# A change to a kernel

A Trainium2 kernel in raw Bass. Each change is traced through the code before it is run; then its result is given, and at the end why.

## The inputs

From the reference program:

~~~python
kernel_name = 'mk_hybrid_d1_jaxref_r4_8c7cec'
~~~

The reference program's inputs, by name, type and shape:

~~~text
L0_attn_a_x: float32 [4, 1024, 256]
L0_attn_a_Wd_q_w: float32 [256, 128]
L0_attn_a_Wd_q_b: float32 [128]
L0_attn_a_Wu_q_w: float32 [128, 256]
L0_attn_a_Wu_q_b: float32 [256]
L0_attn_a_Wq_r_w: float32 [128, 256]
L0_attn_a_Wq_r_b: float32 [256]
L0_attn_a_Wk_r_w: float32 [256, 256]
L0_attn_a_Wk_r_b: float32 [256]
L0_attn_a_Wd_kv_w: float32 [256, 128]
L0_attn_a_Wd_kv_b: float32 [128]
L0_attn_a_Wu_k_w: float32 [128, 256]
L0_attn_a_Wu_k_b: float32 [256]
L0_attn_a_Wu_v_w: float32 [128, 256]
L0_attn_a_Wu_v_b: float32 [256]
L0_attn_a_Wo_w: float32 [256, 256]
L0_attn_a_Wo_b: float32 [256]
L0_attn_b_W_x: float32 [256, 256]
L0_attn_b_W_z: float32 [256, 256]
L0_attn_b_W_params: float32 [96, 256]
L0_attn_b_conv_w: float32 [256, 1, 4]
L0_attn_b_W_dt: float32 [256, 64]
L0_attn_b_b_dt: float32 [256]
L0_attn_b_A_log: float32 [256, 16]
L0_attn_b_D_param: float32 [256]
L0_attn_b_W_out: float32 [256, 256]
L0_ffn_W_fc: float32 [1024, 256]
L0_ffn_W_proj: float32 [256, 1024]
~~~

## The kernel

This version passes the check below. Parts that the changes do not touch are left out, as marked.

~~~python
import numpy as np
from contextlib import ExitStack
import concourse.bass as bass
from concourse import mybir
F32 = mybir.dt.float32
BF16 = mybir.dt.bfloat16
I32 = mybir.dt.int32
ALU = mybir.AluOpType
ACT = mybir.ActivationFunctionType
AX_X = mybir.AxisListType.X
P = 128
B, S, D = 4, 1024, 256
T = B * S
TW = 512
NT = T // TW
TPB = S // TW
DC = D // P
H = 16
HD = D // H
# ... lines 20 to 26 left out
NS = 16
TAPS = 4
# ... lines 29 to 32 left out
SROWS = len(Q_PARTS) * HD
MROWS = SROWS + 3
# ... lines 35 to 57 left out
def by_itself(eng, waited):
    eng.sem_inc(waited, 1)
class Mem:
    def __init__(self, nc, ctx):
        self.nc, self.ctx = nc, ctx
    def sb(self, name, shape, dt=F32):
        return self.ctx.enter_context(self.nc.sbuf_tensor(name, shape, dt))
    def bank(self, name):
        return self.ctx.enter_context(self.nc.psum_tensor(name, [P, TW], F32))
    def sem(self, name):
        return self.ctx.enter_context(self.nc.semaphore(name))
def project(nc, io, xT, vT, split_scr, q_stack, k_stack):
    CHUNKS = 2 * DC
    with ExitStack() as ctx:
# ... lines 72 to 89 left out
        xn = m.sb("xn", [P, 2, DC, TW])
# ... lines 91 to 94 left out
        parts = m.sb("parts", [P, CHUNKS, 3, TW], BF16)
# ... lines 96 to 98 left out
        ident_in, consts_in = m.sem("ident_in"), m.sem("consts_in")
# ... lines 100 to 167 left out
        def _(pe):
# ... lines 169 to 171 left out
            def turn(b, half):
                t = b * 2 + half
                pe.wait_ge(x_in[half], b * 16 + 16)
                for c in range(DC):
                    pe.wait_ge(x_kept, t * DC + c + 1)
                    for j in range(TW // P):
                        mm = nc.tensor.transpose(tr_bank[c][:, j * P:(j + 1) * P],
                                                 xin[:, half, j, c * P:(c + 1) * P], ident[:])
                    mm.then_inc(transposed, 1)
            def mean(b, half):
                t = b * 2 + half
                pe.wait_ge(x_kept, t * DC + 2 * DC)
                pe.wait_ge(centred, t * DC + DC)
                for c in range(DC):
                    mm = nc.tensor.matmul(mean_bank[:], mean_w[:], xT[:, c, bass.ds(t * TW, TW)],
                                          start=(c == 0), stop=(c == DC - 1))
                mm.then_inc(mean_ready, 1)
            def var(b, half):
                t = b * 2 + half
                pe.wait_ge(squared, t * DC + DC)
                pe.wait_ge(rs_step, t * 3 + 1)
                for c in range(DC):
                    mm = nc.tensor.matmul(var_bank[:], mean_w[:], sq[:, c], start=(c == 0), stop=(c == DC - 1))
                mm.then_inc(var_ready, 1)
            def project_unit(t, half, u):
# ... lines 197 to 204 left out
                side, c, kind = 1 - (u - 2) // 3 % 2, (u - 2) // 6, (1, 2, 0)[(u - 2) % 3]
                if u == 4:
                    pe.wait_ge(latent_kept, t * 2 + 2)
                bank = proj[u % 4]
                if u < 2:
                    products = [(bank[:], (wdq, wdkv)[u][:, k], xn[:, half, k]) for k in range(DC)]
                elif u >= 14:
                    for j in range(2):
                        tok = slice((2 * (u - 14) + j) * P, (2 * (u - 14) + j + 1) * P)
                        mm = nc.tensor.matmul(bank[:, j * D:(j + 1) * D], ct[:, 1, tok], wv[:], start=True, stop=True)
# ... lines 215 to 224 left out
                for k, (to, w, x) in enumerate(products):
                    mm = nc.tensor.matmul(to, w, x, start=(k == 0), stop=(k == len(products) - 1))
                mm.then_inc(proj_ready, 1)
            def tile(b, half, with_next):
                t = b * 2 + half
                pe.wait_ge(normed, t * DC + DC)
                for u in range(UNITS):
                    project_unit(t, half, u)
                    if with_next and u == 1:
                        turn(*following(b, half))
                    if with_next and u == 2:
                        mean(*following(b, half))
                    if with_next and u == 5:
                        var(*following(b, half))
# ... lines 239 to 244 left out
        def _(act):
# ... lines 246 to 266 left out
            def high(t, u):
                act.wait_ge(summed, t * CHUNKS + u + 3)
                act.wait_ge(parts_out[u], t * 16 + 16)
                nc.scalar.activation(parts[:, u, 0], full[:, u], ACT.Copy).then_inc(high_kept, 1)
            def middle(t, u):
                act.wait_ge(rest_ready, t * CHUNKS + u + 1)
                nc.scalar.activation(parts[:, u, 1], rest[:, u], ACT.Copy).then_inc(mid_kept, 1)
            def tile(b, half, with_next):
                t = b * 2 + half
                for u in range(2):
                    act.wait_ge(proj_ready, t * UNITS + u + 1)
                    nc.scalar.activation(ct[:, u], proj[u][:], ACT.Identity, bias=bcol[:, u:u + 1])\
                        .then_inc(latent_kept, 1)
                if with_next:
                    keep_x(*following(b, half))
                    square(*following(b, half))
                high(t, 0)
                if with_next:
                    guess(*following(b, half))
                high(t, 1)
                middle(t, 0)
                high(t, 2)
                middle(t, 1)
                high(t, 3)
                middle(t, 2)
                middle(t, 3)
# ... lines 293 to 295 left out
            act.wait_ge(consts_in, CONSTS)
            tiles(act, tile)
        @block.vector
        def _(dve):
            nc.vector.sem_inc(centred, DC)
            nc.vector.sem_inc(rs_step, 1)
            nc.vector.sem_inc(rotated, 2)
            nc.vector.sem_inc(v_kept, 2)
            nc.vector.sem_inc(summed, 2)
            nc.vector.sem_inc(low_kept, CHUNKS)
            def centre(b, half):
                t = b * 2 + half
                dve.wait_ge(mean_ready, t + 1)
                for c in range(DC):
                    nc.vector.tensor_tensor(xc[:, c], xT[:, c, bass.ds(t * TW, TW)], mean_bank[:], ALU.subtract)\
                        .then_inc(centred, 1)
            def finish(b, half):
# ... lines 313 to 323 left out
                for c in range(DC):
                    nc.vector.tensor_tensor(xn[:, half, c], xc[:, c], rs[:, 1], ALU.mult).then_inc(normed, 1)
            def rotate(t, half, u):
# ... lines 327 to 342 left out
                nc.vector.tensor_tensor(full[:, u], r[:, 2], r[:, 1], ALU.add).then_inc(summed, 1)
            def leave_rest(t, u):
                dve.wait_ge(high_kept, t * CHUNKS + u + 1)
                dve.wait_ge(low_kept, t * CHUNKS + u + 1)
                nc.vector.tensor_tensor(rest[:, u], full[:, u], parts[:, u, 0], ALU.subtract).then_inc(rest_ready, 1)
            def low(t, u):
                dve.wait_ge(mid_kept, t * CHUNKS + u + 1)
                nc.vector.tensor_tensor(parts[:, u, 2], rest[:, u], parts[:, u, 1], ALU.subtract).then_inc(low_kept, 1)
# ... lines 351 to 357 left out
            def tile(b, half, with_next):
                t = b * 2 + half
                if with_next:
                    centre(*following(b, half))
                rotate(t, half, 0)
                rotate(t, half, 1)
                leave_rest(t, 0)
                if with_next:
                    finish(*following(b, half))
                rotate(t, half, 2)
                leave_rest(t, 1)
                low(t, 0)
                rotate(t, half, 3)
                leave_rest(t, 2)
                low(t, 1)
                keep_v(b, half, t, 0)
                keep_v(b, half, t, 1)
                leave_rest(t, 3)
                low(t, 2)
                low(t, 3)
            centre(0, 0)
            finish(0, 0)
            dve.wait_ge(consts_in, CONSTS)
            tiles(dve, tile)
def load_stack(eng, split_scr, q, k, g, done):
    heads = split_scr.rearrange("a (h n) s t -> (a h) n s t", h=2)
    q_in, k_in = (heads[bass.ds(g + side * B * NG, 1)].rearrange("a (j i) s t -> (a i) j s t", i=HD) for side in range(2))
    for n in range(len(Q_PARTS)):
        rows = slice(n * HD, (n + 1) * HD)
# ... lines 387 to 393 stand in the diff
    STEPS = 2 * QT
    MB = 3
    TURN_NOW, TURN_NEXT = 2, 10
    with ExitStack() as ctx:
        m = Mem(nc, ctx)
        qs = [q_stack] + [m.sb(f"qs{i}", [P, 2, G, TW], BF16) for i in (1, 2)]
        ks = [k_stack] + [m.sb(f"ks{i}", [P, G, S], BF16) for i in (1, 2)]
        vg = [m.sb(f"vg{i}", [P, QT, G, 2 * HD]) for i in range(3)]
        ident = m.sb("ident_a", [P, P])
        probs = m.sb("probs", [P, 2, G, TW])
        mx = m.sb("mx", [P, 2, HU])
        row_max = m.sb("row_max", [P, 2, HU // 2])
        neg_max = m.sb("neg_max", [HU // 2, 2, P])
# ... lines 407 to 412 stand in the diff
        ident_in, ones_set, v_set = m.sem("ident_in"), m.sem("ones_set"), m.sem("v_set")
        stack_in = [m.sem(f"stack_in{i}") for i in range(3)]
        max_ready, reduced, row_max_ready = m.sem("max_ready"), m.sem("reduced"), m.sem("row_max_ready")
        turned, neg_ready, neg_split = m.sem("turned"), m.sem("neg_ready"), m.sem("neg_split")
        max_rows_in = [m.sem(f"max_rows_in{i}") for i in range(2)]
# ... lines 418 to 423 stand in the diff
            return max_bank[(r + 1 + 4 * (s + 1)) % MB]
        def groups(eng, body):
            with eng.Fori(0, (NGT - 1) // 3) as it:
                for r in range(3):
                    body(it * 3 + r, r, it, True)
            body(NGT - 1, (NGT - 1) % 3, (NGT - 1) // 3, False)
        @block.sync
        def _(sp):
            for h in range(2):
                sp.sem_inc(max_rows_in[h], 16)
                sp.sem_inc(o_out[h], 16)
            def load(g, r):
                load_stack(sp, split_scr, qs[r], ks[r], g, stack_in[r])
            def max_rows(g, r, h):
                sp.wait_ge(neg_split, g * 8 + 4 * h + 12)
                for part in range(3):
                    sp.dma_start(qs[r][SROWS + part:SROWS + part + 1, h], neg_parts[:, h, part, :]).then_inc(max_rows_in[h], 16)
            def o_to_dram(g, h):
# ... lines 442 to 447 stand in the diff
                    sp.wait_ge(scores_ready, g * 2 * STEPS + 1)
# ... lines 449 to 454 stand in the diff
            sp.sem_inc(stack_in[0], STACK_LOAD)
            load(1, 1)
            max_rows(0, 0, 0)
            with sp.Fori(0, (NGT - 4) // 3) as it:
                for r in range(3):
                    body(it * 3 + r, r)
            for g in range((NGT - 4) // 3 * 3, NGT):
# ... lines 462 to 467 stand in the diff
            for i in range(3):
                nc.gpsimd.memset(ks[i][SROWS:MROWS], 1.0).then_inc(ones_set, 1)
                pool.wait_ge(ones_set, 2 * i + 1)
                nc.gpsimd.memset(vg[i][:, :, :, HD:], 1.0).then_inc(ones_set, 1)
                pool.wait_ge(ones_set, 2 * i + 2)
            def v_of(g, r):
                pool.wait_ge(pv_done, g * STEPS + STEPS)
                by_itself(pool, pool_waited)
                nc.gpsimd.tensor_copy(vg[r][:, :, :, 0:HD], vT[:, bass.ds(g, 1), :, :]
                                      .rearrange("p a k (j i) -> p (a k) j i", i=HD)).then_inc(v_set, 1)
            def split(g, h):
# ... lines 479 to 481 left out
                by_itself(pool, pool_waited)
                nc.gpsimd.tensor_copy(neg_parts[:, h, 0], neg_max[:, h]).then_inc(neg_split, 1)
                pool.wait_ge(neg_split, n + 1)
                nc.gpsimd.tensor_tensor(neg_rest[:, h], neg_max[:, h], neg_parts[:, h, 0], ALU.subtract)\
                    .then_inc(neg_split, 1)
                pool.wait_ge(neg_split, n + 2)
                by_itself(pool, pool_waited)
                nc.gpsimd.tensor_copy(neg_parts[:, h, 1], neg_rest[:, h]).then_inc(neg_split, 1)
                pool.wait_ge(neg_split, n + 3)
                nc.gpsimd.tensor_tensor(neg_parts[:, h, 2], neg_rest[:, h], neg_parts[:, h, 1], ALU.subtract)\
# ... lines 492 to 502 left out
        def _(pe):
            pe.sem_inc(scores_ready, 1)
            pe.sem_inc(pv_done, 3 * STEPS)
# ... lines 506 to 511 left out
            def turn(g, h, bank):
                pe.wait_ge(row_max_ready, g * 2 + h + 1)
                nc.tensor.transpose(bank[0:HU // 2, 0:P], row_max[:, h], ident[:]).then_inc(turned, 1)
            def scores(g, r, s, pair):
                pe.wait_ge(probs_ready, g * 2 * STEPS + 2 * s + pair + 1)
                qh, kt = s // QT, s % QT
                for j in (2 * pair, 2 * pair + 1):
                    mm = nc.tensor.matmul(score_bank[pair][:, j % 2], ks[r][0:MROWS, j, kt * P:(kt + 1) * P],
                                          qs[r][0:MROWS, qh, j, :], start=True, stop=True)
                mm.then_inc(scores_ready, 1)
# ... lines 522 to 547 left out
            def pv(g, r, s):
# ... lines 549 to 554 left out
                for j in range(G):
                    mm = nc.tensor.matmul(o_bank[32 * j:32 * j + 32, :], vg[r][:, kt, j], probs[:, s % 2, j],
                                          start=(kt == 0), stop=(kt == QT - 1))
                mm.then_inc(pv_done, 1)
            pe.wait_ge(stack_in[0], STACK_LOAD)
            for n in range(HU):
# ... lines 561 to 563 left out
                for kh in range(2):
                    mm = nc.tensor.matmul(score_bank[n % 2][:, kh], qs[0][0:SROWS, half, j, qt * P:(qt + 1) * P],
                                          ks[0][0:SROWS, j, kh * TW:(kh + 1) * TW], start=True, stop=True)
                mm.then_inc(max_ready, 2)
# ... lines 568 to 575 left out
        def _(act):
            act.sem_inc(probs_ready, 2)
# ... lines 578 to 586 left out
        def _(dve):
            dve.sem_inc(reduced, MB)
            dve.sem_inc(o_kept, 2)
# ... lines 590 to 597 left out
            def negate(g, h, bank):
                dve.wait_ge(turned, g * 2 + h + 1)
                dve.wait_ge(neg_split, g * 8 + 4 * h + 4)
                nc.vector.tensor_scalar(neg_max[:, h], bank[0:HU // 2, 0:P], -1.0, None, ALU.mult)\
                    .then_inc(neg_ready, 1)
            def keep_o(g, qh):
                dve.wait_ge(pv_done, g * STEPS + (3 * STEPS + (qh + 1) * QT))
                dve.wait_ge(o_out[qh], g * 16 + 16)
                nc.vector.tensor_copy(o_sb[:, qh], o_bank[:]).then_inc(o_kept, 1)
            def body(g, r, it, with_next):
                for s in range(STEPS):
                    for i in range(4):
                        if i == 3 and s == TURN_NOW:
                            negate(g, 1, turn_bank(r, s))
                        if i == 3 and s == TURN_NEXT and with_next:
                            negate(g + 1, 0, turn_bank(r, s))
                        if i == 3 and s == 0 and r > 0:
                            keep_o(g - 1, 1)
                        if i == 3 and s == QT:
# ... lines 617 to 622 stand in the diff
                    both_halves(g + 1, 1)
                if r == 2 or not with_next:
                    keep_o(g, 1)
            for n in range(HU):
                half, i = n // (HU // 2), n % (HU // 2)
                dve.wait_ge(max_ready, 2 * n + 2)
                nc.vector.tensor_reduce(row_max[:, half, i:i + 1], score_bank[n % 2][:].rearrange("p a t -> p (a t)"),
                                        AX_X, ALU.max).then_inc(reduced, 2)
                if i == HU // 2 - 1:
                    dve.wait_ge(reduced, 2 * n + 2 + MB)
                    nc.vector.sem_inc(row_max_ready, 1)
# ... lines 634 to 636 left out
class Norm:
    def __init__(self, m, xT, xn_at, tag, done=0):
        self.xT, self.xn_at, self.done = xT, xn_at, done
# ... lines 640 to 642 left out
        self.mean_bank, self.var_bank = m.bank("mean_bank" + tag), m.bank("var_bank" + tag)
        self.set, self.mean_ready, self.centred, self.squared, self.var_ready, self.guessed, self.stepped, self.normed = (
            m.sem(n + tag) for n in ("norm_set", "mean_ready", "centred", "squared", "var_ready", "guessed",
                                     "stepped", "normed"))
    def tile(self, c, t, at):
        return self.xT[:, c, bass.ds((t if at is None else at) * TW, TW)]
    def start_pool(self, nc):
        nc.gpsimd.memset(self.mean_w[:], 1.0 / D).then_inc(self.set, 1)
        nc.gpsimd.memset(self.eps_col[:], EPS).then_inc(self.set, 1)
    def start_pe(self, nc, pe):
        pe.sem_inc(self.var_ready, 1 + self.done)
        if self.done:
            pe.sem_inc(self.mean_ready, self.done)
        pe.wait_ge(self.set, 2)
    def start_dve(self, nc, dve):
        dve.sem_inc(self.centred, DC + self.done * DC)
        dve.sem_inc(self.stepped, 1 + self.done * 3)
        dve.sem_inc(self.normed, DC + self.done * DC)
    def start_act(self, nc, act):
        if self.done:
            act.sem_inc(self.squared, self.done * DC)
            act.sem_inc(self.guessed, self.done * 2)
        act.wait_ge(self.set, 2)
    def mean(self, nc, pe, t, at=None):
        pe.wait_ge(self.centred, t * DC + DC)
        for c in range(DC):
            mm = nc.tensor.matmul(self.mean_bank[:], self.mean_w[:], self.tile(c, t, at), start=(c == 0), stop=(c == DC - 1))
        mm.then_inc(self.mean_ready, 1)
    def centre(self, nc, dve, t, at=None):
        dve.wait_ge(self.mean_ready, t + 1)
        dve.wait_ge(self.normed, t * DC + DC)
        for c in range(DC):
            nc.vector.tensor_tensor(self.xc[:, c], self.tile(c, t, at), self.mean_bank[:], ALU.subtract)\
                .then_inc(self.centred, 1)
# ... lines 677 to 681 left out
    def var(self, nc, pe, t):
        pe.wait_ge(self.squared, t * DC + DC)
        pe.wait_ge(self.stepped, t * 3 + 1)
        for c in range(DC):
            mm = nc.tensor.matmul(self.var_bank[:], self.mean_w[:], self.sq[:, c], start=(c == 0), stop=(c == DC - 1))
        mm.then_inc(self.var_ready, 1)
# ... lines 688 to 693 left out
    def finish(self, nc, dve, t, xn_at=None):
        rs = self.rs
        dve.wait_ge(self.guessed, t * 2 + 2)
        nc.vector.scalar_tensor_tensor(rs[:, 1], self.var_bank[:], EPS, rs[:, 0], ALU.add, ALU.mult)\
            .then_inc(self.stepped, 1)
        dve.wait_ge(self.stepped, t * 3 + 2)
        nc.vector.scalar_tensor_tensor(rs[:, 1], rs[:, 1], -0.5, rs[:, 0], ALU.mult, ALU.mult)\
            .then_inc(self.stepped, 1)
        dve.wait_ge(self.stepped, t * 3 + 3)
        nc.vector.scalar_tensor_tensor(rs[:, 1], rs[:, 1], 1.5, rs[:, 0], ALU.add, ALU.mult).then_inc(self.stepped, 1)
# ... lines 704 to 813 stand in the diff
    return wfc, wpr, xn, [(wfc[:], io["W_fcT"].rearrange("(c p) f -> p c f", p=P)),
                          (wpr[:], io["W_projT"].rearrange("(f p) d -> p f d", p=P))]
def feed_forward(nc, io, xT, tag, given=None, out=None, xn_scan=None, more_loads=()):
    BANKS = 4
    MEAN, VAR, TURN = 2, 5, (5, 7)
    with ExitStack() as ctx:
        m = Mem(nc, ctx)
        wfc, wpr, xn, loads = given or feed_weights(m, io, tag)
# ... lines 822 to 824 left out
        if out is not None:
            ident = m.sb("ident" + tag, [P, P])
            made = m.sb("made" + tag, [P, DC, TW])
            x_out = m.sb("x_out" + tag, [P, TW // P, D])
            ident_in, turned, x_kept, sent = (m.sem(n + tag) for n in ("ident_in", "turned", "x_kept", "sent"))
            out_tiles = out.rearrange("b (i j p) d -> (b i) p j d", j=TW // P, p=P)
        norm = Norm(m, xT, lambda c, t: xn[:, c, bass.ds(t * TW, TW)], tag, done=0 if given is None else 1)
        hid_bank = [m.bank(f"hid_bank{i}" + tag) for i in range(BANKS)]
        y_bank = [m.bank(f"y_bank{c}" + tag) for c in range(DC)]
        turn_bank = norm.mean_bank
        more_in = m.sem("more_in" + tag)
        weights_in, hid_ready, relu_ready, hid_kept, y_ready, fired, x_new = (
            m.sem(n + tag) for n in ("weights_in", "hid_ready", "relu_ready", "hid_kept", "y_ready", "fired", "x_new"))
        block = ctx.enter_context(nc.Block())
        def at_of(t):
            return 0 if isinstance(t, int) and t == NT - 1 else None
        def tiles(eng, tile):
            if out is None:
                with eng.Fori(0, NT - 1) as t:
# ... lines 844 to 851 left out
        def _(sp):
            if given is None:
                for dst, src in loads:
                    sp.dma_start(dst, src).then_inc(weights_in, 16)
            for dst, src in more_loads:
                sp.dma_start(dst, src).then_inc(more_in, 16)
            if more_loads:
                sp.wait_ge(more_in, 16 * len(more_loads))
            if out is not None:
                sp.sem_inc(sent, 16)
                sp.dma_start(ident[:], io["ident"]).then_inc(ident_in, 16)
                with sp.Fori(0, NT) as t:
                    sp.wait_ge(x_kept, t * 2 + 3)
                    sp.dma_start(out_tiles[bass.ds(t, 1)].rearrange("a p j d -> (a p) j d"), x_out[:]).then_inc(sent, 16)
                sp.wait_ge(sent, 16 * NT + 16)
# ... lines 867 to 870 left out
        def _(pe):
# ... lines 872 to 878 left out
            def project(t, f):
                pe.wait_ge(hid_kept, t * FC + f + 1 + BANKS)
                for c in range(DC):
                    if f == 0:
                        pe.wait_ge(x_new, t * DC + c + 1)
                    mm = nc.tensor.matmul(y_bank[c][:], wpr[:, f, c * P:(c + 1) * P], hid[:, f],
                                          start=(f == 0), stop=(f == FC - 1))
                    if f == FC - 1:
                        mm.then_inc(y_ready, 1)
            def turn(t, pair):
                pe.wait_ge(x_new, t * DC + 2 * DC)
                pe.wait_ge(x_kept, t * 2 + pair + 1)
                for j in range(2):
                    for c in range(DC):
                        mm = nc.tensor.transpose(turn_bank[:, (j * DC + c) * P:(j * DC + c + 1) * P],
                                                 made[:, c, (2 * pair + j) * P:(2 * pair + j + 1) * P], ident[:])
                mm.then_inc(turned, 1)
            def tile(t, with_last, with_next):
                pe.wait_ge(norm.normed, t * DC + 2 * DC)
                for f in range(FC):
                    pe.wait_ge(hid_kept, t * FC + f + 1)
                    for c in range(DC):
                        mm = nc.tensor.matmul(hid_bank[f % BANKS][:], wfc[:, c, f * P:(f + 1) * P],
                                              xn[:, c, bass.ds(t * TW, TW)], start=(c == 0), stop=(c == DC - 1))
                    mm.then_inc(hid_ready, 1)
                    if f == MEAN and with_next:
                        if with_last:
                            pe.wait_ge(x_kept, t * 2 - 1)
                        norm.mean(nc, pe, t + 1, at_of(t))
                    if f == VAR and with_next:
                        norm.var(nc, pe, t + 1)
                    if f >= 3:
                        project(t, f - 3)
                    if f in TURN and with_last:
                        if with_next:
                            pe.wait_ge(norm.centred, t * DC + 3 * DC)
                        turn(t - 1, TURN.index(f))
                for f in range(FC - 3, FC):
                    if f == FC - 1 and at_of(t) == 0 and with_next:
                        norm.mean(nc, pe, NT + 1, 1)
                    project(t, f)
                if at_of(t) == 0 and with_next:
                    norm.var(nc, pe, NT + 1)
# ... lines 922 to 926 left out
        def _(act):
            norm.start_act(nc, act)
            if out is not None:
                act.sem_inc(x_kept, 1)
# ... lines 931 to 933 left out
            def keep_turned(t, pair):
                act.wait_ge(sent, t * 16 + 16)
                act.wait_ge(turned, t * 2 + pair + 1)
                nc.scalar.activation(x_out[:, 2 * pair:2 * pair + 2], turn_bank[:].rearrange("p (j d) -> p j d", j=2),
                                     ACT.Copy).then_inc(x_kept, 1)
            def tile(t, with_last, with_next):
                for f in range(FC):
                    act.wait_ge(hid_ready, t * FC + f + 1)
                    act.wait_ge(hid_kept, t * FC + f + BANKS - 1)
                    nc.scalar.activation(relu[:, f % 2], hid_bank[f % BANKS][:], ACT.Relu).then_inc(relu_ready, 1)
                    if f == MEAN + 1 and with_next:
                        norm.square(nc, act, t + 1)
                    if f == VAR + 1 and with_next:
                        norm.guess(nc, act, t + 1)
                    if f in TURN and with_last:
                        keep_turned(t - 1, TURN.index(f))
                if at_of(t) == 0 and with_next:
                    norm.square(nc, act, NT + 1)
                    norm.guess(nc, act, NT + 1)
# ... lines 953 to 964 left out
            def tile(t, with_last, with_next):
                for f in range(FC):
                    dve.wait_ge(relu_ready, t * FC + f + 1)
                    nc.vector.scalar_tensor_tensor(hid[:, f], hid_bank[f % BANKS][:], 0.0, relu[:, f % 2],
                                                   ALU.max, ALU.mult).then_inc(hid_kept, 1)
                    if f == MEAN and with_next:
                        norm.centre(nc, dve, t + 1, at_of(t))
                for_scan = at_of(t) == 0 and with_next
                if with_next:
                    norm.finish(nc, dve, t + 1, (lambda c, t: scan_tokens(c, 0)) if for_scan else None)
                if for_scan:
                    norm.centre(nc, dve, NT + 1, 1)
                n = t * DC * LIF_STEPS
                for k in range(LIF_STEPS):
                    for c in range(DC):
                        if k == 0:
                            dve.wait_ge(y_ready, t * DC + c + 1)
                            nc.vector.tensor_scalar(count[:, c], y_bank[c][:], THETA[0], None, ALU.is_gt)\
                                .then_inc(fired, 1)
                        else:
                            dve.wait_ge(fired, n + DC * (k - 1) + c + 1)
                            nc.vector.scalar_tensor_tensor(count[:, c], y_bank[c][:], THETA[k], count[:, c],
                                                           ALU.is_gt, ALU.add).then_inc(fired, 1)
                if with_last:
                    dve.wait_ge(turned, t * 2)
                for c in range(DC):
                    dve.wait_ge(fired, n + DC * (LIF_STEPS - 1) + c + 1)
                    x = xT[:, c, bass.ds(t * TW, TW)]
                    nc.vector.scalar_tensor_tensor(x if out is None else made[:, c], count[:, c], 1.0 / LIF_STEPS, x,
                                                   ALU.mult, ALU.add).then_inc(x_new, 1)
                if for_scan:
                    norm.finish(nc, dve, NT + 1, lambda c, t: scan_tokens(c, 1))
# ... lines 997 to 1010 left out
def scan(nc, io, xT, xn, w, bc_scr):
    RING = 6
    BC = 6
    D_UNIT = 8
    with ExitStack() as ctx:
# ... lines 1016 to 1047 left out
        (decays, inputs, scaled, scanned, state_kept, weighted, summed, gated, out_made, x_new) = (
            m.sem(n + "_s") for n in ("decays", "inputs", "scaled", "scanned", "state_kept", "weighted", "summed",
                                      "gated", "out_made", "x_new"))
# ... lines 1051 to 1110 left out
        def _(pe):
            def product(bank, pairs, done):
                for k, (to, x) in enumerate(pairs):
                    mm = nc.tensor.matmul(bank, to, x, start=(k == 0), stop=(k == len(pairs) - 1))
                mm.then_inc(done, 1)
            def mean(t):
                pe.wait_ge(soft_made, DC * t)
                product(w0[:], [(mean_w[:], x_of(t, c)) for c in range(DC)], mean_ready)
            def var(t):
                pe.wait_ge(squared, DC * (t - TPB) + DC)
                if t > TPB:
                    pe.wait_ge(x_new, DC * (t - 2))
                else:
                    pe.wait_ge(z_kept, DC * t)
                product(w1[:], [(mean_w[:], sq[:, c]) for c in range(DC)], var_ready)
# ... lines 1126 to 1131 left out
            def u_taps(t, f, taps):
# ... lines 1133 to 1137 left out
                for tap in taps:
                    for c in range(DC):
                        mm = nc.tensor.matmul(w1[:], wtap[:, tap, c, f * P:(f + 1) * P], xn[:, c, at(t, TAPS - 1 - tap)],
# ... lines 1141 to 1165 left out
            def unit_sum(g):
# ... lines 1167 to 1170 left out
                for f in range(DC):
                    mm = nc.tensor.matmul(y_bank[f][:], rec_diag[:, f * NS + n], ring[:, g % RING, f],
# ... lines 1173 to 1348 left out
        def _(dve):
            def centre(t):
                k = t - TPB
                dve.wait_ge(mean_ready, k + 1)
                if k:
                    dve.wait_ge(squared, DC * k)
                for c in range(DC):
                    nc.vector.tensor_tensor(xc[:, c], x_of(t, c), w0[:], ALU.subtract).then_inc(centred, 1)
# ... lines 1357 to 1369 left out
            def soft(t, f):
# ... lines 1371 to 1374 left out
                nc.vector.tensor_tensor(w0[:], w0[:], log_part[:, f], ALU.add).then_inc(soft_step, 1)
# ... lines 1376 to 1378 left out
                nc.vector.tensor_tensor(dt[:, t % 2, f], w0[:], relu_part[:, f], ALU.add).then_inc(soft_made, 1)
            def gate(t):
# ... lines 1381 to 1384 left out
                for f in range(DC):
                    nc.vector.tensor_tensor(gy[:, f], y_bank[f][:], sz[:, t % 2, f], ALU.mult).then_inc(gated, 1)
            def add(t, c, bank):
                dve.wait_ge(out_made, DC * t + c + 1)
                nc.vector.tensor_tensor(x_of(t, c), bank[:], x_of(t, c), ALU.add).then_inc(x_new, 1)
            def scale(g, f, with_small):
# ... lines 1391 to 1394 left out
                if with_small:
# ... lines 1396 to 1402 left out
                    nc.vector.tensor_tensor(x, x, small_part[:], ALU.add).then_inc(scaled, 1)
                else:
                    nc.vector.scalar_tensor_tensor(x, a, 1.0, x, ALU.subtract, ALU.mult).then_inc(scaled, 1)
# ... lines 1406 to 1413 left out
            for tap in range(TAPS):
                nc.vector.tensor_tensor(wtap[:, tap], wtap[:, tap], wx[:], ALU.mult).then_inc(taps_set, 1)
            for c in range(DC):
                nc.vector.tensor_scalar(d_diag[:, c], ident[:], d_par[:, c:c + 1], None, ALU.mult).then_inc(taps_set, 1)
            dve.wait_ge(exp_a, 1)
            nc.vector.tensor_scalar(a_col, a_den, -1.0, None, ALU.mult).then_inc(decay_set, 1)
# ... lines 1420 to 1422 left out
            nc.vector.tensor_scalar(not_small, is_small, -1.0, 1.0, ALU.mult, ALU.add).then_inc(decay_set, 1)
            dve.wait_ge(decay_set, 3)
            nc.vector.scalar_tensor_tensor(a_den, a_col, 1e-10, not_small, ALU.add, ALU.mult).then_inc(decay_set, 1)
            dve.wait_ge(decay_set, 4)
            nc.vector.tensor_tensor(a_den, a_den, is_small, ALU.add).then_inc(decay_set, 1)
            dve.wait_ge(decay_set, 5)
            nc.vector.reciprocal(a_rec, a_den).then_inc(decay_set, 1)
            nc.vector.tensor_copy(neg_a, is_small).then_inc(decay_set, 1)
            dve.wait_ge(decay_set, 7)
            nc.vector.tensor_reduce(small_any[:], neg_a.rearrange("p c n -> p (c n)"), AX_X, ALU.add).then_inc(decay_set, 1)
# ... lines 1433 to 1469 left out
            add(NT - 1, 1, w1)
def lay_out(v):
    a = {k: np.asarray(x) for k, x in v.items()}
    def pairs_swapped(w):
        return w.reshape(*w.shape[:-1], D // 2, 2)[..., ::-1].reshape(w.shape)
# ... lines 1475 to 1480 left out
    theta = np.float32(10000.0) ** (np.float32(-2.0) * np.arange(D // 2, dtype=np.float32)) / np.float32(D // 2)
    angle = np.arange(S, dtype=np.float32)[:, None] * theta.astype(np.float32)[None, :]
    cos, sin = np.cos(angle), np.sin(angle)
    out = {
        "x": at("x"), "ident": np.eye(P, dtype=np.float32),
        "cos": np.repeat(cos.T, 2, axis=0), "sin": np.stack([-sin.T, sin.T], 1).reshape(D, S),
# ... lines 1487 to 1489 left out
        "bv": np.broadcast_to(at("Wu_v_b"), (P, D)), "bcol_attn": bcol,
        "Wo": at("Wo_w"), "bo": cols(at("Wo_b")),
        "head_of": np.repeat(np.eye(H, dtype=np.float32), HD, axis=1),
        "W_fcT": a["L0_ffn_W_fc"].T, "W_projT": a["L0_ffn_W_proj"].T,
        "W_xT": mb("W_x").T, "W_zT": mb("W_z").T, "W_paramsT": mb("W_params").T, "W_dtT": mb("W_dt").T,
        "W_outT": mb("W_out").T, "conv": mb("conv_w").reshape(D, TAPS).T, "b_dt": cols(mb("b_dt")),
        "D_param": cols(mb("D_param")), "A_log": mb("A_log"),
    }
    return {k: np.ascontiguousarray(x) for k, x in out.items()}
# ... lines 1499 to 1521 stand in the diff
def kernel(**inputs):
    import concourse.bacc as bacc
    from concourse.bass_utils import run_bass_kernel_spmd as run
    nc = bacc.Bacc("TRN2", target_bir_lowering=False, num_devices=1)
    arrays = {f"in_{name}_dram": a for name, a in lay_out(inputs).items()}
    io = {name[3:-5]: nc.dram_tensor(name, a.shape, mybir.dt.from_np(a.dtype), kind="ExternalInput").ap()
          for name, a in arrays.items()}
    out = nc.dram_tensor("out_0_dram", (B, S, D), F32, kind="ExternalOutput").ap()
    program(nc, io, out)
    return run(nc, [arrays], core_ids=[0]).results[0]["out_0_dram"]
~~~

## The check

Each version is built for the chip and then run in the instruction-level simulator with its race detector on. The run must end, and the outputs must be finite and agree with the reference within bounds. A version can fail by a data race, a semaphore race, a deadlock, NaN or inf, wrong values, a read of memory that it has not written, or a refusal by the build. The simulator fills memory that was never written with NaN and refuses most reads of bytes that still belong to an earlier tile. The race detector takes semaphore waits and drains, with what follows from them, as order. Queue order serves between TensorE's matmuls and transposes, except in the row-tile case below; on another engine it does not order a compute instruction's write after an earlier compute instruction's read, whatever the distance. It also counts as data races, when nothing orders them, two engines on one PSUM bank and 32-partition quadrant, reads included; two matmuls from different row tiles of one tiling mode into one bank and quadrant; and two Pool instructions in which different Q7 cores both read or both write the same 16 partitions, the cores being counted from each operand's start partition. A wait on an engine's compute instruction covers its earlier compute instructions. Most reads of SBUF or PSUM bytes last written under another tensor's name are refused, padding included.

## Change 1, to the kernel above

~~~diff
--- before.py
+++ after.py
@@ -387,7 +387,24 @@
         eng.dma_start(k[rows], k_in[:, :, K_PARTS[n], :]).then_inc(done, 16)
         for h in range(2):
             eng.dma_start(q[rows, h], q_in[:, :, Q_PARTS[n], h * TW:(h + 1) * TW]).then_inc(done, 16)
-def attend(nc, io, vT, split_scr, q_stack, k_stack, o_scr):
+LOADED = 3
+def load_heads(sp, by_rows, o_in, t, done):
+    b, half = t // TPB, t % TPB
+    for c in range(DC):
+        sp.dma_start(o_in[:, t % LOADED, c, :],
+                     by_rows[b * H + c * (H // DC):b * H + (c + 1) * (H // DC), 0:HD, half * TW:(half + 1) * TW])\
+            .then_inc(done, 16)
+def split_recips(nc, dve, sums, parts, done):
+    nc.vector.reciprocal(sums[:], sums[:]).then_inc(done, 1)
+    dve.wait_ge(done, 1)
+    nc.vector.tensor_copy(parts[:, 0], sums[:]).then_inc(done, 1)
+    dve.wait_ge(done, 2)
+    nc.vector.tensor_tensor(sums[:], sums[:], parts[:, 0], ALU.subtract).then_inc(done, 1)
+    dve.wait_ge(done, 3)
+    nc.vector.tensor_copy(parts[:, 1], sums[:]).then_inc(done, 1)
+    dve.wait_ge(done, 4)
+    nc.vector.tensor_tensor(parts[:, 2], sums[:], parts[:, 1], ALU.subtract).then_inc(done, 1)
+def attend(nc, io, vT, split_scr, q_stack, k_stack, o_scr, recip_scr, recip_heads, o_in):
     NGT = B * NG
     UNITS = G * QT * 2
     HU = UNITS // 2
@@ -407,6 +424,9 @@
         neg_rest = m.sb("neg_rest", [HU // 2, 2, P])
         neg_parts = m.sb("neg_parts", [HU // 2, 2, 3, P], BF16)
         o_sb = m.sb("o_sb", [P, 2, TW])
+        EARLY = (B - 1) * H
+        sums = m.sb("early_sums", [2 * EARLY, TW])
+        recip_parts = m.sb("early_parts", [2 * EARLY, 3, TW], BF16)
         max_bank = [m.bank(f"max_bank{i}") for i in range(MB)]
         score_bank = [m.ctx.enter_context(nc.psum_tensor(f"score_bank{i}", [P, 2, TW], F32)) for i in range(2)]
         o_bank = m.bank("o_bank")
@@ -418,6 +438,9 @@
         scores_ready, probs_ready, pv_done = m.sem("scores_ready"), m.sem("probs_ready"), m.sem("pv_done")
         o_kept = m.sem("o_kept")
         o_out = [m.sem(f"o_out{i}") for i in range(2)]
+        sums_in, recip_split, recips_out, recips_in, early_in = (
+            m.sem(n) for n in ("early_sums_in", "early_split", "early_out", "early_back", "early_heads"))
+        by_rows = o_scr.rearrange("g (j r) t -> (g j) r t", r=2 * HD)
         pool_waited = m.sem("pool_waited_attend")
         block = ctx.enter_context(nc.Block())
         def turn_bank(r, s):
@@ -442,6 +465,19 @@
                 sp.wait_ge(o_kept, g * 2 + h + 3)
                 sp.dma_start(o_scr[bass.ds(g, 1), :, h * TW:(h + 1) * TW].rearrange("a p t -> (a p) t"), o_sb[:, h])\
                     .then_inc(o_out[h], 16)
+            def early_batches():
+                for h in range(2):
+                    sp.wait_ge(o_out[h], 16 * (NGT - 1) + 16)
+                sp.dma_start(sums[:], by_rows[0:EARLY, HD, :].rearrange("g (h t) -> g h t", t=TW)).then_inc(sums_in, 16)
+                for t in range(LOADED):
+                    load_heads(sp, by_rows, o_in, t, early_in)
+                sp.wait_ge(recip_split, 5)
+                sp.dma_start(recip_scr[:, 0:EARLY].rearrange("s g (h t) -> (g h) s t", t=TW), recip_parts[:])\
+                    .then_inc(recips_out, 16)
+                sp.wait_ge(recips_out, 16)
+                for part in range(3):
+                    sp.dma_start(recip_heads[part * H:(part + 1) * H, 0:B - 1],
+                                 recip_scr[part, 0:EARLY].rearrange("(b h) t -> h b t", h=H)).then_inc(recips_in, 16)
             def body(g, r, with_next=True, with_load=True):
                 max_rows(g, r, 1)
                 if with_load:
@@ -449,6 +485,8 @@
                     load(g + 2, (r + 2) % 3)
                 if with_next:
                     max_rows(g + 1, (r + 1) % 3, 0)
+                else:
+                    early_batches()
                 o_to_dram(g, 0)
                 o_to_dram(g, 1)
             sp.dma_start(ident[:], io["ident"]).then_inc(ident_in, 16)
@@ -462,6 +500,8 @@
                 body(g, g % 3, g < NGT - 1, g < NGT - 2)
             for h in range(2):
                 sp.wait_ge(o_out[h], 16 * NGT + 16)
+            sp.wait_ge(recips_in, 48)
+            sp.wait_ge(early_in, 16 * DC * LOADED)
         @block.gpsimd
         def _(pool):
             pool.sem_inc(neg_split, 8)
@@ -617,6 +657,9 @@
                             keep_o(g, 0)
                         if with_next:
                             maximum(g + 1, (r + 1) % 3, 4 * s + i)
+                        elif s == 4 and i == 0:
+                            dve.wait_ge(sums_in, 16)
+                            split_recips(nc, dve, sums, recip_parts, recip_split)
                     if s == QT - 1 and with_next:
                         both_halves(g + 1, 0)
                 if with_next:
@@ -704,110 +747,117 @@
         dve.wait_ge(self.stepped, t * 3 + 4)
         for c in range(DC):
             nc.vector.tensor_tensor((xn_at or self.xn_at)(c, t), self.xc[:, c], rs[:, 1], ALU.mult).then_inc(self.normed, 1)
-def merge_heads(nc, io, xT, o_scr, recip_scr, xn, more_loads):
+def merge_heads(nc, io, xT, o_scr, recip_scr, recip_heads, o_in, xn, more_loads):
     with ExitStack() as ctx:
         m = Mem(nc, ctx)
+        PT = 8
         wo = m.sb("wo", [P, DC, D])
         bo = m.sb("bo", [P, DC])
-        head_of = m.sb("head_of", [H, D])
-        sums = m.sb("sums", [P, TW])
-        recips = m.sb("recips", [P, TW])
-        by_head = m.sb("by_head", [H, B, S])
-        o_in = m.sb("o_in", [P, 2, DC, TW])
+        head_parts = m.sb("head_parts", [3 * H, D], BF16)
+        head_rows = m.sb("head_rows", [3 * H, D])
+        sums = m.sb("sums", [H * PT, S // PT])
+        recip_parts = m.sb("recip_parts", [H * PT, 3, S // PT], BF16)
         o_n = m.sb("o_n", [P, 2, DC, TW])
-        recip_bank = [m.bank(f"recip_bank{c}") for c in range(DC)]
-        out_bank = [m.bank(f"out_bank{c}") for c in range(DC)]
+        spread_bank = [m.bank(f"spread_bank{c}") for c in range(DC)]
+        out_bank = [[m.bank(f"out_bank{i}{c}") for c in range(DC)] for i in range(2)]
         norm = Norm(m, xT, lambda c, t: xn[:, c, 0:TW], "_mh")
         more_in = m.sem("more_in_mh")
-        consts_in, sums_in, recips_out, by_head_in = (m.sem(n) for n in ("mh_consts", "sums_in", "recips_out", "by_head_in"))
-        heads_in = [m.sem(f"heads_in{i}") for i in range(2)]
-        recips_ready, spread, divided, out_ready, x_new = (m.sem(n) for n in ("recips_ready", "spread", "divided", "out_ready", "mh_x_new"))
+        consts_in, head_set, sums_in, recip_split, recips_out, recips_in = (
+            m.sem(n) for n in ("mh_consts", "head_set", "sums_in", "recip_split", "recips_out", "recips_in"))
+        heads_in = [m.sem(f"heads_in{i}") for i in range(LOADED)]
+        spread, divided, out_ready, x_new = (m.sem(n) for n in ("spread", "divided", "out_ready", "mh_x_new"))
         by_rows = o_scr.rearrange("g (j r) t -> (g j) r t", r=2 * HD)
-        pe_waited = m.sem("pe_waited_merge_heads")
+        HEADS0 = (B - 1) * H
         block = ctx.enter_context(nc.Block())
         @block.sync
         def _(sp):
-            sp.dma_start(sums[:], by_rows[:, HD, :].rearrange("g (h t) -> g h t", t=TW)).then_inc(sums_in, 16)
-            for dst, src in ((wo[:], io["Wo"].rearrange("(c p) n -> p c n", p=P)), (bo[:], io["bo"]), (head_of[:], io["head_of"])):
+            sp.dma_start(sums[:], by_rows[HEADS0:, HD, :].rearrange("g (h t) -> g h t", h=PT)).then_inc(sums_in, 16)
+            for part in range(3):
+                sp.dma_start(head_rows[part * H:(part + 1) * H], io["head_of"]).then_inc(consts_in, 16)
+            for dst, src in ((wo[:], io["Wo"].rearrange("(c p) n -> p c n", p=P)), (bo[:], io["bo"])):
                 sp.dma_start(dst, src).then_inc(consts_in, 16)
-            def load(b, half):
-                for c in range(DC):
-                    sp.dma_start(o_in[:, half, c, :],
-                                 by_rows[bass.ds(b * H + c * (H // DC), H // DC), 0:HD, half * TW:(half + 1) * TW])\
-                        .then_inc(heads_in[half], 16)
-            load(0, 0)
-            load(0, 1)
-            sp.wait_ge(recips_ready, 1)
-            sp.dma_start(recip_scr.rearrange("g (h t) -> (g h) t", t=TW), recips[:]).then_inc(recips_out, 16)
+            sp.wait_ge(recip_split, 5)
+            sp.dma_start(recip_scr[:, HEADS0:].rearrange("s g (h t) -> (g h) s t", h=PT), recip_parts[:])\
+                .then_inc(recips_out, 16)
             sp.wait_ge(recips_out, 16)
-            sp.dma_start(by_head[:], recip_scr.rearrange("(b h) t -> h b t", h=H)).then_inc(by_head_in, 16)
-            with sp.Fori(1, B) as b:
-                for half in range(2):
-                    sp.wait_ge(divided, b * 2 * DC + half * DC)
-                    load(b, half)
+            for part in range(3):
+                sp.dma_start(recip_heads[part * H:(part + 1) * H, B - 1], recip_scr[part, HEADS0:]).then_inc(recips_in, 16)
+            for t in range(LOADED, NT):
+                sp.wait_ge(divided, DC * (t - LOADED) + DC)
+                load_heads(sp, by_rows, o_in, t, heads_in[t % LOADED])
             for dst, src in more_loads:
                 sp.dma_start(dst, src).then_inc(more_in, 16)
             sp.wait_ge(more_in, 16 * len(more_loads))
         @block.tensor
         def _(pe):
-            pe.wait_ge(consts_in, 48)
-            pe.wait_ge(by_head_in, 16)
-            def tile(b, half):
-                t = b * 2 + half
+            def spread_tile(t):
+                b, half = t // TPB, t % TPB
+                if b == B - 1:
+                    pe.wait_ge(recips_in, 48)
+                if t:
+                    pe.wait_ge(divided, DC * t)
                 for c in range(DC):
-                    pe.wait_ge(divided, t * DC + c + 1)
-                    by_itself(pe, pe_waited)
-                    nc.tensor.matmul(recip_bank[c][:], head_of[:, c * P:(c + 1) * P],
-                                     by_head[:, bass.ds(b, 1), half * TW:(half + 1) * TW].rearrange("h a t -> h (a t)"),
-                                     start=True, stop=True).then_inc(spread, 1)
-                pe.wait_ge(divided, t * DC + 2 * DC)
+                    nc.tensor.matmul(spread_bank[c][:], head_parts[:, c * P:(c + 1) * P],
+                                     recip_heads[:, b, half * TW:(half + 1) * TW], start=True, stop=True).then_inc(spread, 1)
+            def project(t):
+                pe.wait_ge(divided, DC * t + DC)
+                if t >= 2:
+                    pe.wait_ge(x_new, DC * (t - 1))
                 for c in range(DC):
-                    pe.wait_ge(x_new, t * DC + c + 1)
                     for k in range(DC):
-                        mm = nc.tensor.matmul(out_bank[c][:], wo[:, k, c * P:(c + 1) * P], o_n[:, half, k],
+                        mm = nc.tensor.matmul(out_bank[t % 2][c][:], wo[:, k, c * P:(c + 1) * P], o_n[:, t % 2, k],
                                               start=(k == 0), stop=(k == DC - 1))
                     mm.then_inc(out_ready, 1)
-            with pe.Fori(0, B - 1) as b:
-                tile(b, 0)
-                tile(b, 1)
+            pe.wait_ge(head_set, 1)
+            spread_tile(0)
+            pe.wait_ge(consts_in, 80)
             norm.start_pe(nc, pe)
-            norm.mean(nc, pe, 0)
-            tile(B - 1, 0)
-            norm.var(nc, pe, 0)
-            tile(B - 1, 1)
+            for t in range(NT):
+                if t + 1 < NT:
+                    spread_tile(t + 1)
+                if t == 3:
+                    pe.wait_ge(x_new, DC)
+                    norm.mean(nc, pe, 0)
+                if t == 5:
+                    norm.var(nc, pe, 0)
+                project(t)
         @block.gpsimd
         def _(pool):
             norm.start_pool(nc)
         @block.scalar
         def _(act):
+            act.wait_ge(consts_in, 80)
+            nc.scalar.activation(head_parts[:], head_rows[:], ACT.Copy).then_inc(head_set, 1)
             norm.start_act(nc, act)
             norm.square(nc, act, 0)
             norm.guess(nc, act, 0)
         @block.vector
         def _(dve):
-            dve.sem_inc(divided, DC)
-            dve.sem_inc(x_new, DC)
-            dve.wait_ge(sums_in, 16)
-            nc.vector.reciprocal(recips[:], sums[:]).then_inc(recips_ready, 1)
-            def tile(b, half):
-                t = b * 2 + half
+            def divide(t):
+                if t >= LOADED:
+                    dve.wait_ge(heads_in[t % LOADED], 16 * DC * (t // LOADED))
+                if t >= 2:
+                    dve.wait_ge(out_ready, DC * (t - 1))
                 for c in range(DC):
-                    dve.wait_ge(spread, t * DC + c + 1)
-                    dve.wait_ge(heads_in[half], b * 32 + 32)
-                    nc.vector.tensor_tensor(o_n[:, half, c], o_in[:, half, c], recip_bank[c][:], ALU.mult)\
+                    dve.wait_ge(spread, DC * t + c + 1)
+                    nc.vector.tensor_tensor(o_n[:, t % 2, c], o_in[:, t % LOADED, c], spread_bank[c][:], ALU.mult)\
                         .then_inc(divided, 1)
+            def add(t):
                 for c in range(DC):
-                    dve.wait_ge(out_ready, t * DC + c + 1)
-                    x = xT[:, c, bass.ds(t * TW, TW)]
-                    nc.vector.scalar_tensor_tensor(x, out_bank[c][:], bo[:, c:c + 1], x, ALU.add, ALU.add)\
+                    dve.wait_ge(out_ready, DC * t + c + 1)
+                    x = xT[:, c, t * TW:(t + 1) * TW]
+                    nc.vector.scalar_tensor_tensor(x, out_bank[t % 2][c][:], bo[:, c:c + 1], x, ALU.add, ALU.add)\
                         .then_inc(x_new, 1)
             norm.start_dve(nc, dve)
-            with dve.Fori(0, B - 1) as b:
-                tile(b, 0)
-                tile(b, 1)
-            norm.centre(nc, dve, 0)
-            tile(B - 1, 0)
-            tile(B - 1, 1)
+            divide(0)
+            dve.wait_ge(sums_in, 16)
+            split_recips(nc, dve, sums, recip_parts, recip_split)
+            for t in range(NT):
+                if t + 1 < NT:
+                    divide(t + 1)
+                if t == 5:
+                    norm.centre(nc, dve, 0)
+                add(t)
             norm.finish(nc, dve, 0)
 def feed_weights(m, io, tag):
     wfc, wpr, xn = m.sb("wfc" + tag, [P, DC, FF]), m.sb("wpr" + tag, [P, FC, D]), m.sb("xn" + tag, [P, DC, T])
@@ -1499,23 +1549,25 @@
 def program(nc, io, out):
     qk_parts = nc.dram_tensor("qk_parts", (B * 2 * DC, P, 3, S), BF16, kind="Internal").ap()
     o_scr = nc.dram_tensor("o_scr", (B * NG, P, S), F32, kind="Internal").ap()
-    recip_scr = nc.dram_tensor("recip_scr", (B * H, S), F32, kind="Internal").ap()
+    recip_scr = nc.dram_tensor("recip_scr", (3, B * H, S), BF16, kind="Internal").ap()
     bc_scr = nc.dram_tensor("bc_scr", (NT, 2 * NS, TW), F32, kind="Internal").ap()
     with ExitStack() as ctx:
         xT = ctx.enter_context(nc.sbuf_tensor("xT", [P, DC, T], F32))
+        recip_heads = ctx.enter_context(nc.sbuf_tensor("recip_heads", [3 * H, B, S], BF16))
+        o_in = ctx.enter_context(nc.sbuf_tensor("o_in", [P, LOADED, DC, TW], F32))
         with ExitStack() as first:
             vT = first.enter_context(nc.sbuf_tensor("vT", [P, B * NG, QT, G * HD], F32))
             q_stack = first.enter_context(nc.sbuf_tensor("qs0", [P, 2, G, TW], BF16))
             k_stack = first.enter_context(nc.sbuf_tensor("ks0", [P, G, S], BF16))
             project(nc, io, xT, vT, qk_parts, q_stack, k_stack)
-            attend(nc, io, vT, qk_parts, q_stack, k_stack, o_scr)
+            attend(nc, io, vT, qk_parts, q_stack, k_stack, o_scr, recip_scr, recip_heads, o_in)
         with ExitStack() as second:
             m = Mem(nc, second)
             xn_scan = m.sb("xn_s", [P, DC, TAPS - 1 + S])
             w, loads = scan_weights(m, io)
             with ExitStack() as feed:
                 given = feed_weights(Mem(nc, feed), io, "_f1")
-                merge_heads(nc, io, xT, o_scr, recip_scr, given[2], given[3])
+                merge_heads(nc, io, xT, o_scr, recip_scr, recip_heads, o_in, given[2], given[3])
                 feed_forward(nc, io, xT, "_f1", given=given, xn_scan=xn_scan, more_loads=loads)
             scan(nc, io, xT, xn_scan, w, bc_scr)
         feed_forward(nc, io, xT, "_f2", out=out)
~~~

### Trace

1. Hunks in order.
 - `load_heads`, `split_recips`, `LOADED = 3`: new helpers for `o_in`, and for `sums` with bf16 `parts`.
 - `attend` allocations: `early_sums` [96,512], `early_parts` [96,3,512], five semaphores, `by_rows`.
 - SP: `early_batches()` in the last body, and two closing waits.
 - DVE: `split_recips` at `s == 4 and i == 0` of the last group.
 - `merge_heads`: static loop, bf16 spread with K = 48, three `o_in` slots, four `out_bank`s.
 - `program`: `recip_scr` becomes (3,64,1024) bf16; `recip_heads` and `o_in` live in the outer stack.

2. Shapes of the early DMAs. `o_scr` is (16,128,1024), so `by_rows` is [64,32,1024] and `EARLY` = 48.
 - `by_rows[0:EARLY, HD, :]` is [48,1024], split as [48,2,512]: 96 runs of 512, which fill `sums` [96,512] in order.
 - Row HD = 16 of each head is the ones column of `vg` (`vg[i][:, :, :, HD:]` is set to 1.0), hence the softmax sum.
 - `recip_scr[:, 0:EARLY]` as `(g h) s t` has steps 1024 and 512, which merge into 96 rows of step 512.
 - `recip_heads[part * H:(part + 1) * H, 0:B - 1]` is [16,3,1024], and the source `h b t` is [16,3,1024]. The shapes agree.

3. Does the early read see finished `o_scr` rows? `sp.wait_ge(o_out[h], 16 * (NGT - 1) + 16)` is 256. The count starts at 16 and gains 16 per group, so 256 means groups 0 to 14 have landed. `keep_o` waits on `o_out` before refilling `o_sb`, so each semaphore has one DMA in flight, and the Trainium skill's warning on its DMA page about two transfers sharing a count does not apply. Rows 0 to 47 are groups 0 to 11. Group 15 writes other rows.

4. Can the last group lock up? SP in body 15 issues `max_rows(15, 0, 1)`, which waits `neg_split` >= 136. DVE's `negate(15, 1)` comes at s = 2, i = 3, before the new wait at s = 4. SP then waits for `o_out` 256; `keep_o(14, 1)` ran at the end of DVE body 14, because r = 2 there, and `o_to_dram(14, 1)` precedes `early_batches` in SP order. So `sums_in` comes, DVE makes the five steps, SP passes `recip_split` 5, and only then does `o_to_dram(15, 0)` wait for `keep_o(15, 0)` at s = 8. That `keep_o` needs `o_out` 256, already reached. No cycle. The `elif` runs only where `with_next` is False, thus once.

5. Is `split_recips` ordered on DVE? Reciprocal in place gives 1; the copy waits 1 and gives 2; the subtract in place waits 2, so the copy's read is complete; the second copy waits 3; the last subtract waits 4 and gives 5. Every read after write and write after read has a wait. All operands start at partition 0, in SBUF. Outputs in bf16 on DVE already exist in `low`.

6. What carries over the block edge? SP ends `attend` with `recips_in` 48 (3 DMAs) and `early_in` 16·2·3 = 96 (6 DMAs). Both sets have landed before `merge_heads`, under the names `recip_heads` and `o_in`. Batches 0 to 2 of all 48 rows are written; batch 3 comes in `merge_heads`.

7. Batch 3: `sums` [128,128] takes `by_rows[48:, 16, :]` as [16,8,128], 128 runs of 128. The store to `recip_scr[:, 48:]` is (g h) s t = [128,3,128]. SP waits `recips_out` 16, then three loads raise `recips_in` to 48. PE's `spread_tile(6)` and `spread_tile(7)` have b = 3 and wait 48. Earlier tiles read other columns of `recip_heads`.

8. Spread operands: `consts_in` totals 3 + 2 = 5 DMAs, 80. ACT waits 80 and copies `head_rows` into `head_parts`; PE waits `head_set`. Stationary [48,128] and moving [48,512] are both bf16, output one bank. The three parts of each reciprocal sum in fp32 PSUM with weight 1.0, which keeps precision near fp32. All row tiles start at row 0.

9. `o_in` slots. Load 3 waits `divided` >= 2, tile 0. Load 6 waits `divided` >= 8, tile 3, and tile 3 itself waited `heads_in[0]` >= 32, so the slot semaphore has one tile in flight. `divide(6)` waits 64. Load 7 waits 10, tile 4. The last `heads_in[1]` wait is also 64, with two loads (4 and 7). Exact.

10. Banks and `o_n`. `spread_tile(t)` waits `divided` >= 2t, so tile t−1 has been read. `project(t)` waits `divided` 2t+2 and, from t = 2, `x_new` 2(t−1), so `out_bank[t % 2]` of tile t−2 has been read. `divide(t)` waits `out_ready` 2(t−1), so `o_n` slot t−2 has been consumed. The removed initial increments of `divided` and `x_new` match these new zero-based counts. Banks: 2 + 4 + mean + var = 8, exactly the eight banks the Trainium skill's PSUM page gives per partition.

11. Norm interleave. At t = 3 PE waits `x_new` 2, then means xT tile 0. `centre` at DVE t = 5 waits `mean_ready` 1, which also orders it after `add(0)`. PE's `var` at t = 5 comes after `spread_tile(6)`, which lets `divide(6)` finish and `centre` run; ACT squares, `var` proceeds, then `project(5)` feeds `add(5)`. `divide(6)` needs `out_ready` 10, from `project(4)`. At t = 6, `divide(7)` needs 12, from `project(5)`. At t = 7 nothing is divided and `add(7)` waits 16. No cycle.

12. Does `add` read `bo` before it lands? DVE has no `consts_in` wait, but `out_ready` follows PE's `consts_in` 80. Closed through PE.

13. Space. The outer stack gains `recip_heads` 4·1024·2 = 8 KiB and `o_in` 3·2·512·4 = 12 KiB per partition for the whole program. `attend`: 32 + 32 + 16 + 32 + 12 + 16 + 4 + about 4.4 is some 148 KiB, plus 20 and 5, near 173 KiB against about 208. In `scan` and `project` most allocations are in lines left out, so those totals cannot be formed; this stays a residual doubt.

14. Weighing: no fault is met in the printed lines. The riskiest new access is the early read of `o_scr` and the load into `o_in` while attention still runs, closed by the `o_out` wait at 256 and the `early_in` wait at 96. The open doubt is 20 KiB more held through `scan`. The forecast is that the version passes.

Verdict before the run: it passes the check (chance of passing: 80 in 100).

### Result

The version passed the check. It also gave the right result on a Trainium2 chip.

## Why change 1 passed

A near version failed with a semaphore race:

~~~text
SemaphoreRace: DVE (I-5877) waits for semaphore $170 heads_in >= 32, which can be met by SP (I-5718) (incremented it to 16), SP (I-5719) (incremented it to 32) and also by SP (I-5724) (incremented it to 80), SP (I-5725) (incremented it to 96): on hardware the wait may pass after either.
~~~

From that version to this one:

~~~diff
--- before.py
+++ after.py
@@ -763,6 +763,7 @@
         norm = Norm(m, xT, lambda c, t: xn[:, c, 0:TW], "_mh")
         more_in = m.sem("more_in_mh")
-        consts_in, head_set, sums_in, recip_split, recips_out, recips_in, heads_in = (
-            m.sem(n) for n in ("mh_consts", "head_set", "sums_in", "recip_split", "recips_out", "recips_in", "heads_in"))
+        consts_in, head_set, sums_in, recip_split, recips_out, recips_in = (
+            m.sem(n) for n in ("mh_consts", "head_set", "sums_in", "recip_split", "recips_out", "recips_in"))
+        heads_in = [m.sem(f"heads_in{i}") for i in range(LOADED)]
         spread, divided, out_ready, x_new = (m.sem(n) for n in ("spread", "divided", "out_ready", "mh_x_new"))
         by_rows = o_scr.rearrange("g (j r) t -> (g j) r t", r=2 * HD)
@@ -784,5 +785,5 @@
             for t in range(LOADED, NT):
                 sp.wait_ge(divided, DC * (t - LOADED) + DC)
-                load_heads(sp, by_rows, o_in, t, heads_in)
+                load_heads(sp, by_rows, o_in, t, heads_in[t % LOADED])
             for dst, src in more_loads:
                 sp.dma_start(dst, src).then_inc(more_in, 16)
@@ -835,5 +836,5 @@
             def divide(t):
                 if t >= LOADED:
-                    dve.wait_ge(heads_in, 16 * DC * (t - LOADED) + 16 * DC)
+                    dve.wait_ge(heads_in[t % LOADED], 16 * DC * (t // LOADED))
                 if t >= 2:
                     dve.wait_ge(out_ready, DC * (t - 1))
~~~

The place that could most easily have broken is the reuse of the three `o_in` slots: tiles 3 to 7 are loaded while DVE still divides earlier ones, and each load is two DMAs. The passing version gives each slot its own semaphore, `heads_in = [m.sem(f"heads_in{i}") for i in range(LOADED)]`, and waits `16 * DC * (t // LOADED)`. Load 6 waits `divided` >= 8, which tile 3 reaches only after its own wait for 32 on `heads_in[0]`; so no increment of load 6 can help meet that 32, and 64 means both loads have landed. Slot 1 (tiles 4 and 7) goes the same way; slot 2 holds tile 5 alone.

The near version had one `heads_in` for all. Its message names a DVE wait for 32 with SP increments to 16 and 32 (tile 3's two DMAs, by the values) and others to 80 and 96 (tile 5's). Load 5 needs only `divided` >= 6, tile 2, so it can be in flight while tile 3 is awaited.

The rule is in the message and in the Trainium skill's DMA page: two DMAs in flight on one semaphore can fill the count before the first has landed, hence one semaphore per in-flight slot. The hazard is real on the chip; the near version on a chip is not run.

The trace in hindsight. Step 9 decided it: `divided` >= 8 for load 6, with "one tile in flight" per slot semaphore, and the 64 for tiles 6 and 7, recount correctly.

Step 3 is true: `keep_o` waits on `o_out[qh]` before it refills `o_sb`, so each `o_out` semaphore has one DMA in flight; it starts at 16 and stands at 256 after group 14.

Step 13 left `scan` and `project` open, since most of their allocations are in lines left out; the pass settles that the build had room. Step 4 rests on the SP and DVE bodies, which are printed, while PE's part is partly left out; the pass found no deadlock there. The other counts, 48, 80, 96 and the eight banks, recount as written.

To carry over. When loads into a ring of buffers are issued ahead, check that, on each semaphore a consumer waits on, every increment the wait does not count is ordered after that wait or after the increments it counts, by working out which count releases the next load on it.
